# A change to a kernel

A Trainium2 kernel in Tile for eight cores. Each change is traced through the code before it is run; then its result is given, and at the end why.

## The inputs

From the reference program:

~~~python
kernel_name = 'mk_adj_resnorm_d2_adj_r2_6dec98'
~~~

The reference program's inputs, by name, type and shape, before any split over the cores:

~~~text
x: bfloat16 [32, 256, 384]
adj: bfloat16 [32, 256, 256]
L0_gnn_W_left: bfloat16 [2, 384, 384]
L0_gnn_W_right: bfloat16 [2, 384, 384]
L0_gnn_W_lin: bfloat16 [2, 384, 384]
L0_gnn_b_lin: bfloat16 [2, 384]
L0_gnn_ln_a: bfloat16 [2, 384]
L0_gnn_ln_b: bfloat16 [2, 384]
L1_gnn_Wl: bfloat16 [2, 384, 384]
L1_gnn_bl: bfloat16 [2, 384]
L1_gnn_Ws: bfloat16 [2, 384, 384]
L1_gnn_bs: bfloat16 [2, 384]
L1_gnn_Wr: bfloat16 [2, 384, 384]
L1_gnn_br: bfloat16 [2, 384]
L1_gnn_ln_w: bfloat16 [2, 384]
L1_gnn_ln_b: bfloat16 [2, 384]
~~~

## The kernel

This version passes the check below.

~~~python
import math
import concourse.tile as tile
from concourse import bass, mybir
from concourse.libnrt import PhysicalAddress, get_dma_mask_from_physical, logical_to_physical_core_id
P = 128
S = 256
D = 384
NB = 4
ORDER = (
    "0000000000000000000000000000000000000000000000000011111111110000000000111111111100000000001111111111"
    "2222222222000000000011111111112222222222000000000011111111112222222222333333333300000000001111111111"
    "2222222222333333333300000000001111111111222222222233333333330000000000111111111122222222223333333333"
    "0000000000111111111122222222223333333333000000000011111111112222222222333333333300000000001111111111"
    "2222222222333333333300000000001111111111222222222233333333330000000000111111111122222222223333333333"
    "1111111111222222222233333333331111111111222222222233333333331111111111222222222233333333331111111111"
    "22222222223333333333222222222233333333332222222222333333333333333333333333333333"
)
MANUAL = lambda ET: {ET.PE, ET.DVE, ET.Activation, ET.Pool}
BF = mybir.dt.bfloat16
F32 = mybir.dt.float32
ALU = mybir.AluOpType
ACT = mybir.ActivationFunctionType
AX = mybir.AxisListType
TEMPER = float(math.sqrt(D))
def input_shard_spec():
    eight = ("core_a", "core_b", "hbm")
    spec = {"x": (eight, None, None), "adj": (eight, None, None)}
    for nm in "lsr":
        spec[f"L1_gnn_W{nm}"] = (None, eight, None)
    return spec
def kernel(tc: tile.TileContext, ins: dict, outs: list) -> None:
    nc = tc.nc
    ET = mybir.EngineType
    out = outs[0]
    from contextlib import ExitStack
    with ExitStack() as es:
        const = es.enter_context(tc.tile_pool(name="const", bufs=1))
        stage = es.enter_context(tc.tile_pool(name="stage", bufs=2))
        work = es.enter_context(tc.tile_pool(name="work", bufs=3))
        small = es.enter_context(tc.tile_pool(name="small", bufs=8))
        psum = es.enter_context(tc.tile_pool(name="psum", bufs=8, space=bass.MemoryType.PSUM))
        def bank(shape, dt=F32):
            return psum.tile(shape, dt, tag="bank", name="bank")
        xs = [const.tile([P, 2, D], BF, name=f"x{b}") for b in range(NB)]
        adjs = [const.tile([P, 2, S], BF, name=f"adj{b}") for b in range(NB)]
        W, bc, bias3 = {}, {}, []
        def load_x(b):
            nc.sync.dma_start(out=xs[b][:], in_=ins["x"][b].rearrange("(i p) d -> p i d", p=P))
        def load_adj(b):
            nc.sync.dma_start(out=adjs[b][:], in_=ins["adj"][b].rearrange("(i p) d -> p i d", p=P))
        def load_w(name, l):
            if "left" in name or "right" in name:
                t = const.tile([P, 3, D], BF, name=f"{name}{l}")
            else:
                t = stage.tile([P, 3, D], BF, name="wstage")
            nc.sync.dma_start(out=t[:], in_=ins[name][l].rearrange("(c p) h -> p c h", p=P))
            W[name, l] = t
        def load_bc(name, l):
            t = const.tile([P, D], BF, name=f"bc_{name}{l}")
            nc.sync.dma_start(out=t[:], in_=ins[name][l].partition_broadcast(P))
            bc[name, l] = t
        load_x(0)
        load_w("L0_gnn_W_left", 0)
        load_w("L0_gnn_W_right", 0)
        load_adj(0)
        load_w("L0_gnn_W_lin", 0)
        load_bc("L0_gnn_b_lin", 0)
        load_x(1)
        load_adj(1)
        load_x(2)
        load_adj(2)
        load_x(3)
        load_adj(3)
        rows = const.tile([12, P], BF, name="rows")
        for k, nm in enumerate(("L0_gnn_ln_a", "L0_gnn_ln_b", "L1_gnn_ln_w", "L1_gnn_ln_b")):
            nc.sync.dma_start(out=rows[3 * k:3 * k + 3, :], in_=ins[nm][0].rearrange("(c p) -> c p", p=P))
        wsh = const.tile([96, 3, D], BF, name="wsh")
        for k, nm in enumerate("lrs"):
            nc.sync.dma_start(out=wsh[:, k, :], in_=ins[f"L1_gnn_W{nm}"][:].rearrange("l o h -> (l o) h"))
        load_w("L0_gnn_W_lin", 1)
        load_w("L0_gnn_W_left", 1)
        load_w("L0_gnn_W_right", 1)
        load_bc("L0_gnn_b_lin", 1)
        load_bc("L0_gnn_ln_a", 1)
        load_bc("L0_gnn_ln_b", 1)
        for l in range(2):
            t = const.tile([P, 3, D], BF, name=f"bias3{l}")
            for k, nm in enumerate("lrs"):
                nc.sync.dma_start(out=t[:, k, :], in_=ins[f"L1_gnn_b{nm}"][l].partition_broadcast(P))
            bias3.append(t)
        load_bc("L1_gnn_ln_w", 1)
        load_bc("L1_gnn_ln_b", 1)
        ones = const.tile([P, P], BF, name="ones")
        nc.vector.memset(ones[:], 1.0)
        ident = const.tile([P, P], BF, name="ident")
        nc.gpsimd.affine_select(out=ident[:], in_=ones[:], compare_op=ALU.is_equal, fill=0.0, base=0,
                                pattern=[[-1, P]], channel_multiplier=1)
        powc = const.tile([P, 4], F32, name="powc")
        nc.vector.memset(powc[:, 0:2], 0.5)
        nc.vector.memset(powc[:, 2:4], -0.5)
        hv = []
        for b in range(NB):
            t = const.tile([P, 2, 3, D + 2], BF, name=f"hv{b}")
            nc.gpsimd.memset(t[:, :, :, D:D + 2], 1.0)
            hv.append(t)
        wall = const.tile([P, 8, 864], BF, name="wall")
        everys = [const.tile([P, 7, 2 * D], BF, name=f"every{b}") for b in range(NB)]
        cols = const.tile([P, 12], F32, name="cols")
        A0, A1, AT = [None] * NB, [None] * NB, [None] * NB
        WT = {}
        def load_cols():
            pc = bank([P, 12], BF)
            nc.tensor.transpose(pc[:], rows[:], ident[0:12, 0:12])
            nc.vector.tensor_copy(cols[:], pc[:])
        def transpose_w(name, l):
            src = W[name, l]
            t = const.tile([P, 3, D], BF, name=f"T{name}{l}")
            WT[name, l] = [t[:, hc, :] for hc in range(3)]
            for hc in range(3):
                ps = bank([P, 3, P], BF)
                for oc in range(3):
                    nc.tensor.transpose(ps[:, oc, :], src[:, oc, hc * P:(hc + 1) * P], ident[:])
                dst = t[:, hc, :].rearrange("p (o q) -> p o q", o=3)
                yield
                if hc == 1:
                    nc.scalar.copy(dst, ps[:])
                else:
                    nc.vector.tensor_copy(dst, ps[:])
                yield
        def gather_w(cc):
            mine = const.tile([P, 3, 3, 96], BF, name="wmine")
            ps = bank([P, 3, 3, 96], BF)
            for k in range(3):
                for hc in range(3):
                    nc.tensor.transpose(ps[:, hc, k, :], wsh[:, k, hc * P:(hc + 1) * P], ident[0:96, 0:96])
            yield
            nc.scalar.copy(mine[:], ps[:])
            yield
            inc = cc.remote_dma_broadcast_einops(wall[:], mine[:].rearrange("p a b c -> p (a b c)"), remote_sem=cc.sems[NB],
                                                 repeat="R p f -> S p R f")
            cc.wait_inc(cc.sems[NB], inc, acquire=[wall[:]])
            for k, nm in enumerate("lrs"):
                for l in range(2):
                    WT[f"L1_gnn_W{nm}", l] = [wall[:, :, hc * 288 + k * 96 + l * 48:hc * 288 + k * 96 + l * 48 + 48] for hc in range(3)]
            yield
        def tri(out_ap, in_ap, cmp, sg):
            nc.gpsimd.affine_select(out=out_ap, in_=in_ap, compare_op=cmp, fill=0.0, base=0,
                                    pattern=[[0, 2], [-sg, P]], channel_multiplier=sg)
        def prep_adj(b):
            ps = bank([P, 4, P], BF)
            for J in range(2):
                for I in range(2):
                    nc.tensor.transpose(ps[:, 2 * J + I, :], adjs[b][:, I, J * P:(J + 1) * P], ident[:])
            yield
            at = const.tile([P, 4, P], BF, name=f"AT{b}")
            nc.vector.tensor_copy(at[:], ps[:])
            AT[b] = at
            A0[b] = const.tile([P, 6, P], BF, name=f"A0{b}")
            A1[b] = const.tile([P, 3, 2, P], BF, name=f"A1{b}")
        def prep_masks0(b):
            a0, at = A0[b], AT[b]
            dT = at[:, 0:4:3, :]
            dN = adjs[b][:].rearrange("p i (j q) -> p (i j) q", q=P)[:, 0:4:3, :]
            tri(a0[:, 0:5:4, :], dT, ALU.is_ge, 1)
            tri(a0[:, 1:6:4, :], dN, ALU.is_gt, -1)
            nc.gpsimd.tensor_copy(a0[:, 2, :], adjs[b][:, 0, P:S])
            nc.gpsimd.tensor_copy(a0[:, 3, :], at[:, 2, :])
        def prep_masks1(b):
            a1, dT = A1[b], AT[b][:, 0:4:3, :]
            tri(a1[:, 0], dT, ALU.is_gt, 1)
            tri(a1[:, 1], dT, ALU.is_gt, -1)
            tri(a1[:, 2], dT, ALU.is_equal, 1)
        def transpose_rows(b, src, scale=None, bias=None):
            hT = work.tile([P, 3, S], BF, name=f"hT{b}", bufs=2)
            ps = bank([P, 3, 2, P], BF)
            for c in range(3):
                for I in range(2):
                    nc.tensor.transpose(ps[:, c, I, :], src[:, I, c * P:(c + 1) * P], ident[:])
            yield
            pv = ps[:].rearrange("p c i q -> p c (i q)")
            if scale is None:
                nc.scalar.copy(hT[:], pv)
                yield
            else:
                for c in range(3):
                    nc.scalar.activation(hT[:, c, :], pv[:, c, :], ACT.Relu, scale=scale[:, c:c + 1], bias=bias[:, c:c + 1])
                    yield
            return hT
        def project(hT, I, wt, dst, bias=None):
            ps = bank([P, D])
            for c in range(3):
                nc.tensor.matmul(ps[:], lhsT=hT[:, c, I * P:(I + 1) * P], rhs=wt[c], start=c == 0, stop=c == 2)
            yield
            if bias is None:
                nc.scalar.copy(dst, ps[:])
            else:
                nc.vector.tensor_tensor(dst, ps[:], bias, ALU.add)
            yield
        def row_stats(srcs):
            st = small.tile([P, 2, 6], F32, name="st")
            mv = small.tile([P, 2, 2], F32, name="mv")
            for I in range(2):
                nc.vector.bn_stats(st[:, I, :], srcs[I])
            for I in range(2):
                nc.vector.bn_aggr(mv[:, I, :], st[:, I, :])
            return mv
        def pow_(dst, src, k):
            nc.gpsimd.tensor_tensor(dst, src, powc[:, 2 * k:2 * k + 2], ALU.pow)
        def neg_shift(mv, r):
            nb = small.tile([P, 2], F32, name="nb")
            nc.vector.scalar_tensor_tensor(nb[:], mv[:, :, 0], -1.0, r[:], ALU.mult, ALU.mult)
            return nb
        def normalise(ctx, r, nb):
            nz = work.tile([P, 2, D], BF, name="nz", bufs=4)
            for I in range(2):
                nc.scalar.activation(nz[:, I, :], ctx[I][:, 0:D], ACT.Identity, scale=r[:, I:I + 1], bias=nb[:, I:I + 1])
                yield
            return nz
        def shifted(res, bvec):
            bx = work.tile([P, 2, D], BF, name="bx", bufs=4)
            nc.gpsimd.tensor_tensor(bx[:], res[:], bvec[:].unsqueeze(1).to_broadcast([P, 2, D]), ALU.add)
            return bx
        def residual_norm(nz, a, bx, res, dst):
            t1 = work.tile([P, 2, D], BF, name="t1", bufs=2)
            nc.vector.tensor_tensor(t1[:], nz[:], a[:].unsqueeze(1).to_broadcast([P, 2, D]), ALU.mult)
            yield
            nc.gpsimd.tensor_tensor(t1[:], t1[:], bx[:], ALU.add)
            yield
            y = work.tile([P, 2, D], BF, name="y", bufs=2)
            nc.vector.tensor_tensor(y[:], t1[:], res[:], ALU.max)
            mv = row_stats([y[:, 0, :], y[:, 1, :]])
            ve = small.tile([P, 2], F32, name="ve")
            nc.vector.tensor_scalar(ve[:], mv[:, :, 1], 1e-5, None, ALU.add)
            yield
            r = small.tile([P, 2], F32, name="r")
            pow_(r[:], ve[:], 1)
            yield
            for I in range(2):
                nc.vector.tensor_scalar(dst[:, I, :], y[:, I, :], mv[:, I, 0:1], r[:, I:I + 1], ALU.subtract, ALU.mult)
            yield
        def l0_layer(b, l, hT):
            w = (W["L0_gnn_W_left", l], W["L0_gnn_W_right", l])
            PT = [work.tile([P, 3, S], BF, name=f"PT{k}", bufs=2) for k in range(2)]
            flat = [(k, hc) for k in range(2) for hc in range(3)]
            for g in range(3):
                ps = bank([P, 2, S])
                for k in range(2):
                    side, hc = flat[2 * g + k]
                    for oc in range(3):
                        nc.tensor.matmul(ps[:, k, :], lhsT=w[side][:, oc, hc * P:(hc + 1) * P], rhs=hT[:, oc, :], start=oc == 0, stop=oc == 2)
                yield
                if g == 0:
                    nc.scalar.copy(PT[0][:, 0:2, :], ps[:])
                elif g == 2:
                    nc.scalar.copy(PT[1][:, 1:3, :], ps[:])
                else:
                    nc.scalar.copy(PT[0][:, 2, :], ps[:, 0, :])
                    nc.vector.tensor_copy(PT[1][:, 0, :], ps[:, 1, :])
                yield
            for I in range(2):
                yield from project(hT, I, WT["L0_gnn_W_lin", l], hv[b][:, I, 0, 0:D], bc["L0_gnn_b_lin", l][:])
            um = work.tile([P, 6, P], F32, name="um", bufs=2)
            for J in range(2):
                ps = bank([P, 3, P])
                wide, lone = (PT[1], PT[0]) if J == 0 else (PT[0], PT[1])
                w0 = 1 - J
                for c in range(3):
                    nc.tensor.matmul(ps[:, w0:w0 + 2, :], lhsT=hT[:, c, J * P:(J + 1) * P], rhs=wide[:, c, :], start=c == 0, stop=c == 2)
                for c in range(3):
                    nc.tensor.matmul(ps[:, 2 * J, :], lhsT=hT[:, c, J * P:(J + 1) * P], rhs=lone[:, c, J * P:(J + 1) * P],
                                     start=c == 0, stop=c == 2)
                yield
                nc.vector.tensor_tensor(um[:, 3 * J:3 * J + 3, :], ps[:], A0[b][:, 3 * J:3 * J + 3, :], ALU.mult)
                if J == 0:
                    yield
            nc.vector.tensor_tensor(um[:, 1:5:3, :], um[:, 1:5:3, :], um[:, 0:6:5, :], ALU.add)
            yield
            E = work.tile([P, 4, P], BF, name="E", bufs=4)
            nc.scalar.activation(E[:], um[:, 1:5, :], ACT.Exp, scale=1.0 / TEMPER)
            yield
            Em = work.tile([P, 4, P], BF, name="Em")
            nc.vector.tensor_tensor(Em[:], E[:], AT[b][:], ALU.mult)
            yield
            ctx = []
            st = small.tile([P, 2, 6], F32, name="st")
            for I in range(2):
                ps = bank([P, D + 1])
                for J in range(2):
                    nc.tensor.matmul(ps[:], lhsT=Em[:, 2 * J + I, :], rhs=hv[b][:, J, 0, 0:D + 1], start=J == 0, stop=J == 1)
                ctx.append(ps)
                yield
                nc.vector.bn_stats(st[:, I, :], ps[:, 0:D])
                yield
            mv = small.tile([P, 2, 2], F32, name="mv")
            for I in range(2):
                nc.vector.bn_aggr(mv[:, I, :], st[:, I, :])
            se = small.tile([P, 2], F32, name="se")
            for I in range(2):
                nc.vector.tensor_scalar(se[:, I:I + 1], ctx[I][:, D:D + 1], 1e-10, 1e-3, ALU.add, ALU.mult)
            yield
            sg = small.tile([P, 2], F32, name="sg")
            pow_(sg[:], mv[:, :, 1], 0)
            yield
            den = small.tile([P, 2], F32, name="den")
            nc.vector.scalar_tensor_tensor(den[:], sg[:], math.sqrt(D / (D - 1.0)), se[:], ALU.mult, ALU.add)
            r = small.tile([P, 2], F32, name="r")
            nc.vector.reciprocal(r[:], den[:])
            nb = neg_shift(mv, r)
            yield
            nz = yield from normalise(ctx, r, nb)
            return nz
        def l1_layer(b, l, hT, apart=False):
            ps = bank([P, 2, S])
            for J in range(2):
                for c in range(3):
                    nc.tensor.matmul(ps[:, J, :], lhsT=hT[:, c, J * P:(J + 1) * P], rhs=hT[:, c, :],
                                     start=J == 0 and c == 0, stop=False, skip_group_check=True)
            yield
            m = small.tile([P, 2], F32, name="m")
            nc.vector.tensor_reduce(m[:], ps[:], axis=AX.X, op=ALU.max)
            dg = work.tile([P, 2, P], BF, name="dg")
            for I in range(2):
                nc.vector.tensor_scalar(dg[:, I, :], ident[:], m[:, I:I + 1], -1.0, ALU.mult, ALU.mult)
            yield
            for I in range(2):
                for k, nm in enumerate("lrs"):
                    yield from project(hT, I, WT[f"L1_gnn_W{nm}", l], hv[b][:, I, k, 0:D], bias3[l][:, k, :] if I else None)
                    if I == 0 and k == 1:
                        for J in range(2):
                            nc.tensor.matmul(ps[:, J, :], lhsT=ones[:], rhs=dg[:].rearrange("p i q -> p (i q)"), start=False, stop=J == 1,
                                             skip_group_check=True)
                        yield
                        E = work.tile([P, 4, P], BF, name="E", bufs=4)
                        nc.scalar.activation(E[:].rearrange("p (a b) c -> p a (b c)", a=2), ps[:], ACT.Exp, scale=1.0 / TEMPER)
                        yield
                if I == 0:
                    nc.gpsimd.tensor_tensor(hv[b][:, 0, :, 0:D], hv[b][:, 0, :, 0:D], bias3[l][:], ALU.add)
                    yield
                    Eo = work.tile([P, 2, P], BF, name="Eo")
                    nc.gpsimd.tensor_tensor(Eo[:], E[:, 1:3, :], AT[b][:, 1:3, :], ALU.mult)
                    yield
                    Ed = work.tile([P, 3, 2, P], BF, name="Ed")
                    nc.vector.tensor_tensor(Ed[:], E[:, 0:4:3, :].unsqueeze(1).to_broadcast([P, 3, 2, P]), A1[b][:], ALU.mult)
                    yield
            ctx = []
            st = small.tile([P, 2, 6], F32, name="st")
            mv = small.tile([P, 2, 2], F32, name="mv")
            v = small.tile([P, 2], F32, name="v")
            r = small.tile([P, 2], F32, name="r")
            for I in range(2):
                pc = bank([P, D + 2])
                for k in range(3):
                    nc.tensor.matmul(pc[:, 0:D + 1], lhsT=Ed[:, k, I, :], rhs=hv[b][:, I, k, 0:D + 1], start=k == 0, stop=False, skip_group_check=True)
                nc.tensor.matmul(pc[:, 0:D + 1], lhsT=Eo[:, 1 - I, :], rhs=hv[b][:, 1 - I, I, 0:D + 1], start=False, stop=False,
                                 skip_group_check=True)
                for J in range(2):
                    nc.tensor.matmul(pc[:, D + 1:D + 2], lhsT=E[:, 2 * J + I, :], rhs=ones[:, 0:1], start=False, stop=J == 1, skip_group_check=True)
                ctx.append(pc)
                yield
                nc.vector.bn_stats(st[:, I, :], pc[:, 0:D])
                if apart:
                    variance(v, mv, st, ctx, [I])
                    yield
                    nc.gpsimd.tensor_tensor(r[:, I:I + 1], v[:, I:I + 1], powc[:, 2:3], ALU.pow)
                yield
            if not apart:
                variance(v, mv, st, ctx, range(2))
                yield
                pow_(r[:], v[:], 1)
                yield
            nb = neg_shift(mv, r)
            yield
            nz = yield from normalise(ctx, r, nb)
            return nz
        def variance(v, mv, st, ctx, rows):
            lo, hi = rows[0], rows[-1] + 1
            sz = small.tile([P, 2, 2], F32, name="sz")
            q = small.tile([P, 2], F32, name="q")
            q2 = small.tile([P, 2], F32, name="q2")
            for I in rows:
                nc.vector.tensor_copy(sz[:, I, :], ctx[I][:, D:D + 2])
                nc.vector.bn_aggr(mv[:, I, :], st[:, I, :])
            nc.vector.scalar_tensor_tensor(q[:, lo:hi], sz[:, lo:hi, 1], 1e-10, sz[:, lo:hi, 0], ALU.mult, ALU.add)
            nc.vector.scalar_tensor_tensor(q2[:, lo:hi], q[:, lo:hi], 1e-12, q[:, lo:hi], ALU.mult, ALU.mult)
            nc.vector.tensor_tensor(v[:, lo:hi], q2[:, lo:hi], mv[:, lo:hi, 1], ALU.add)
        def last_norm(b, nz, a, bx, res, cc):
            t1 = work.tile([P, 2, D], BF, name="t1", bufs=2)
            y = work.tile([P, 2, D], BF, name="y", bufs=2)
            o = work.tile([P, 2, D], BF, name="o", bufs=2)
            st = small.tile([P, 2, 6], F32, name="st")
            mv = small.tile([P, 2, 2], F32, name="mv")
            ve = small.tile([P, 2], F32, name="ve")
            r = small.tile([P, 2], F32, name="r")
            for I in range(2):
                nc.vector.tensor_tensor(t1[:, I, :], nz[:, I, :], a[:], ALU.mult)
                nc.vector.tensor_tensor(t1[:, I, :], t1[:, I, :], bx[:, I, :], ALU.add)
                nc.vector.tensor_tensor(y[:, I, :], t1[:, I, :], res[:, I, :], ALU.max)
                nc.vector.bn_stats(st[:, I, :], y[:, I, :])
                nc.vector.bn_aggr(mv[:, I, :], st[:, I, :])
                nc.vector.tensor_scalar(ve[:, I:I + 1], mv[:, I, 1:2], 1e-5, None, ALU.add)
                yield
                nc.gpsimd.tensor_tensor(r[:, I:I + 1], ve[:, I:I + 1], powc[:, 2:3], ALU.pow)
                yield
            for I in range(2):
                nc.vector.tensor_scalar(o[:, I, :], y[:, I, :], mv[:, I, 0:1], r[:, I:I + 1], ALU.subtract, ALU.mult)
                yield
                send(cc, b, o, I)
                yield
        def batch(b, cc):
            hT = yield from transpose_rows(b, xs[b])
            yield from prep_adj(b)
            if b == 0:
                yield from transpose_w("L0_gnn_W_lin", 0)
            prep_masks0(b)
            yield
            nz = yield from l0_layer(b, 0, hT)
            if b == 0:
                load_cols()
                yield
            prep_masks1(b)
            yield
            if b == 0:
                yield from transpose_w("L0_gnn_W_lin", 1)
                yield from gather_w(cc)
            hT = yield from transpose_rows(b, nz, cols[:, 0:3], cols[:, 3:6])
            bx = shifted(xs[b], bc["L0_gnn_ln_b", 1])
            yield
            nz = yield from l0_layer(b, 1, hT)
            x1 = work.tile([P, 2, D], BF, name=f"x1{b}", bufs=1)
            yield from residual_norm(nz, bc["L0_gnn_ln_a", 1], bx, xs[b], x1)
            hT = yield from transpose_rows(b, x1)
            nz = yield from l1_layer(b, 0, hT)
            hT = yield from transpose_rows(b, nz, cols[:, 6:9], cols[:, 9:12])
            bx = shifted(x1, bc["L1_gnn_ln_b", 1])
            yield
            a = bc["L1_gnn_ln_w", 1]
            apart = b == NB - 1
            nz = yield from l1_layer(b, 1, hT, apart)
            if apart:
                yield from last_norm(b, nz, a, bx, x1, cc)
                return
            o = work.tile([P, 2, D], BF, name="o", bufs=2)
            yield from residual_norm(nz, a, bx, x1, o)
            send(cc, b, o)
            yield
        def send(cc, b, o, part=None):
            parts = range(2) if part is None else [part]
            lo, hi = parts[0] * D, (parts[-1] + 1) * D
            sem = cc.sems[b if not part else NB + 1]
            ov = out[:].rearrange("(r bb) (i p) d -> bb i p r d", r=8, p=P)
            for arm in tc.SwitchCoreId([ET.Pool, ET.SP]):
                base = arm.logical - arm.logical % 8
                phys = [logical_to_physical_core_id(base + r, arm.node_id_4 & 1, trn_type="TRN2") for r in range(8)]
                rank = arm.logical % 8
                root = PhysicalAddress.from_phys(phys[0], node_id=arm.node_id_4)
                masks = [get_dma_mask_from_physical(p, phys[0]) for p in phys]
                if rank:
                    cc.remote_dma(everys[b][:, rank - 1, lo:hi], o[:].rearrange("p i d -> p (i d)")[:, lo:hi], remote_sem=sem,
                                  pid=root.pnc, routing_id=root.rid, dma_engine_mask=masks[rank])
                else:
                    cc.wait_inc(sem, sum(m.bit_count() for m in masks[1:]), acquire=[everys[b][:, :, lo:hi]])
                    for I in parts:
                        nc.sync.dma_start(out=ov[b, I, :, 0, :], in_=o[:, I, :])
                    for I in parts:
                        nc.sync.dma_start(out=ov[b, I, :, 1:8, :], in_=everys[b][:, :, I * D:(I + 1) * D])
        with tc.collective(replica_groups=[list(range(8))], shared_outs=[wall[:]] + [e[:] for e in everys], sems=NB + 2) as cc, \
                tc.manual_schedule(engines=MANUAL(ET)):
            gens = [batch(b, cc) for b in range(NB)]
            for c in ORDER:
                print("UNIT", c, nc.next_id(), flush=True)
                next(gens[int(c)], None)
~~~

## The check

Each version is built for the chip and then run in the instruction-level simulator with its race detector on. The run must end, and the outputs must be finite and agree with the reference within bounds. A version can fail by a data race, a semaphore race, a deadlock, NaN or inf, wrong values, a read of memory that it has not written, or a refusal by the build. The simulator fills memory that was never written with NaN and refuses most reads of bytes that still belong to an earlier tile. Tile gives a tile its slot at its first write; tiles of one tag take their slots in the order in which the code first writes them, while other ready work may be reordered; a deadlock over slots is found when the kernel is built.

## Change 1, to the kernel above

~~~diff
--- before.py
+++ after.py
@@ -6,14 +6,15 @@
 S = 256
 D = 384
 NB = 4
+DVE_BIAS = ((3, 1),)
 ORDER = (
     "0000000000000000000000000000000000000000000000000011111111110000000000111111111100000000001111111111"
     "2222222222000000000011111111112222222222000000000011111111112222222222333333333300000000001111111111"
     "2222222222333333333300000000001111111111222222222233333333330000000000111111111122222222223333333333"
     "0000000000111111111122222222223333333333000000000011111111112222222222333333333300000000001111111111"
     "2222222222333333333300000000001111111111222222222233333333330000000000111111111122222222223333333333"
-    "1111111111222222222233333333331111111111222222222233333333331111111111222222222233333333331111111111"
-    "22222222223333333333222222222233333333332222222222333333333333333333333333333333"
+    "0000011111111112222222222333333333311111111112222222222333333333311111111112222222222333333333311111"
+    "1111122222222223333333333111112222222222333333333322222222223333333333222223333333333333333333333333"
 )
 MANUAL = lambda ET: {ET.PE, ET.DVE, ET.Activation, ET.Pool}
 BF = mybir.dt.bfloat16
@@ -229,11 +230,9 @@
             y = work.tile([P, 2, D], BF, name="y", bufs=2)
             nc.vector.tensor_tensor(y[:], t1[:], res[:], ALU.max)
             mv = row_stats([y[:, 0, :], y[:, 1, :]])
-            ve = small.tile([P, 2], F32, name="ve")
-            nc.vector.tensor_scalar(ve[:], mv[:, :, 1], 1e-5, None, ALU.add)
             yield
             r = small.tile([P, 2], F32, name="r")
-            pow_(r[:], ve[:], 1)
+            nc.gpsimd.scalar_tensor_tensor(r[:], mv[:, :, 1], 1e-5, powc[:, 2:4], ALU.add, ALU.pow)
             yield
             for I in range(2):
                 nc.vector.tensor_scalar(dst[:, I, :], y[:, I, :], mv[:, I, 0:1], r[:, I:I + 1], ALU.subtract, ALU.mult)
@@ -256,6 +255,12 @@
                 else:
                     nc.scalar.copy(PT[0][:, 2, :], ps[:, 0, :])
                     nc.vector.tensor_copy(PT[1][:, 0, :], ps[:, 1, :])
+                yield
+            if l == 0:
+                yield from prep_adj(b)
+                if b == 0:
+                    yield from transpose_w("L0_gnn_W_lin", 0)
+                prep_masks0(b)
                 yield
             for I in range(2):
                 yield from project(hT, I, WT["L0_gnn_W_lin", l], hv[b][:, I, 0, 0:D], bc["L0_gnn_b_lin", l][:])
@@ -283,21 +288,22 @@
             yield
             ctx = []
             st = small.tile([P, 2, 6], F32, name="st")
+            mv = small.tile([P, 2, 2], F32, name="mv")
+            se = small.tile([P, 2], F32, name="se")
             for I in range(2):
                 ps = bank([P, D + 1])
                 for J in range(2):
                     nc.tensor.matmul(ps[:], lhsT=Em[:, 2 * J + I, :], rhs=hv[b][:, J, 0, 0:D + 1], start=J == 0, stop=J == 1)
                 ctx.append(ps)
                 yield
+                if I:
+                    nc.vector.bn_aggr(mv[:, 0, :], st[:, 0, :])
+                    nc.vector.tensor_scalar(se[:, 0:1], ctx[0][:, D:D + 1], 1e-10, 1e-3, ALU.add, ALU.mult)
                 nc.vector.bn_stats(st[:, I, :], ps[:, 0:D])
-                yield
-            mv = small.tile([P, 2, 2], F32, name="mv")
-            for I in range(2):
-                nc.vector.bn_aggr(mv[:, I, :], st[:, I, :])
-            se = small.tile([P, 2], F32, name="se")
-            for I in range(2):
-                nc.vector.tensor_scalar(se[:, I:I + 1], ctx[I][:, D:D + 1], 1e-10, 1e-3, ALU.add, ALU.mult)
-            yield
+                if I:
+                    nc.vector.tensor_scalar(se[:, 1:2], ps[:, D:D + 1], 1e-10, 1e-3, ALU.add, ALU.mult)
+                    nc.vector.bn_aggr(mv[:, 1, :], st[:, 1, :])
+                yield
             sg = small.tile([P, 2], F32, name="sg")
             pow_(sg[:], mv[:, :, 1], 0)
             yield
@@ -305,7 +311,8 @@
             nc.vector.scalar_tensor_tensor(den[:], sg[:], math.sqrt(D / (D - 1.0)), se[:], ALU.mult, ALU.add)
             r = small.tile([P, 2], F32, name="r")
             nc.vector.reciprocal(r[:], den[:])
-            nb = neg_shift(mv, r)
+            nb = small.tile([P, 2], F32, name="nb")
+            nc.vector.scalar_tensor_tensor(nb[:], mv[:, :, 0], -1.0, den[:], ALU.mult, ALU.divide)
             yield
             nz = yield from normalise(ctx, r, nb)
             return nz
@@ -334,7 +341,8 @@
                         nc.scalar.activation(E[:].rearrange("p (a b) c -> p a (b c)", a=2), ps[:], ACT.Exp, scale=1.0 / TEMPER)
                         yield
                 if I == 0:
-                    nc.gpsimd.tensor_tensor(hv[b][:, 0, :, 0:D], hv[b][:, 0, :, 0:D], bias3[l][:], ALU.add)
+                    eng = nc.vector if (b, l) in DVE_BIAS else nc.gpsimd
+                    eng.tensor_tensor(hv[b][:, 0, :, 0:D], hv[b][:, 0, :, 0:D], bias3[l][:], ALU.add)
                     yield
                     Eo = work.tile([P, 2, P], BF, name="Eo")
                     nc.gpsimd.tensor_tensor(Eo[:], E[:, 1:3, :], AT[b][:, 1:3, :], ALU.mult)
@@ -345,6 +353,8 @@
             ctx = []
             st = small.tile([P, 2, 6], F32, name="st")
             mv = small.tile([P, 2, 2], F32, name="mv")
+            sz = small.tile([P, 2, 2], F32, name="sz")
+            q = small.tile([P, 2], F32, name="q")
             v = small.tile([P, 2], F32, name="v")
             r = small.tile([P, 2], F32, name="r")
             for I in range(2):
@@ -357,49 +367,47 @@
                     nc.tensor.matmul(pc[:, D + 1:D + 2], lhsT=E[:, 2 * J + I, :], rhs=ones[:, 0:1], start=False, stop=J == 1, skip_group_check=True)
                 ctx.append(pc)
                 yield
-                nc.vector.bn_stats(st[:, I, :], pc[:, 0:D])
+                rows = slice(I, I + 1) if apart else slice(0, 2)
+                nc.vector.tensor_copy(sz[:, I, :], pc[:, D:D + 2])
+                if I and not apart:
+                    nc.vector.bn_aggr(mv[:, 0, :], st[:, 0, :])
                 if apart:
-                    variance(v, mv, st, ctx, [I])
-                    yield
-                    nc.gpsimd.tensor_tensor(r[:, I:I + 1], v[:, I:I + 1], powc[:, 2:3], ALU.pow)
-                yield
-            if not apart:
-                variance(v, mv, st, ctx, range(2))
-                yield
-                pow_(r[:], v[:], 1)
-                yield
+                    nc.vector.bn_stats(st[:, I, :], pc[:, 0:D])
+                if I or apart:
+                    nc.vector.scalar_tensor_tensor(q[:, rows], sz[:, rows, 1], 1e-10, sz[:, rows, 0], ALU.mult, ALU.add)
+                if not apart:
+                    nc.vector.bn_stats(st[:, I, :], pc[:, 0:D])
+                if I or apart:
+                    nc.vector.bn_aggr(mv[:, I, :], st[:, I, :])
+                    nc.vector.scalar_tensor_tensor(q[:, rows], q[:, rows], 1e-12, q[:, rows], ALU.mult, ALU.mult)
+                    nc.vector.tensor_tensor(v[:, rows], q[:, rows], mv[:, rows, 1], ALU.add)
+                yield
+                if I or apart:
+                    nc.gpsimd.tensor_tensor(r[:, rows], v[:, rows], powc[:, 2:3] if apart else powc[:, 2:4], ALU.pow)
+                    yield
+            if apart:
+                return ctx, mv, r
             nb = neg_shift(mv, r)
             yield
             nz = yield from normalise(ctx, r, nb)
             return nz
-        def variance(v, mv, st, ctx, rows):
-            lo, hi = rows[0], rows[-1] + 1
-            sz = small.tile([P, 2, 2], F32, name="sz")
-            q = small.tile([P, 2], F32, name="q")
-            q2 = small.tile([P, 2], F32, name="q2")
-            for I in rows:
-                nc.vector.tensor_copy(sz[:, I, :], ctx[I][:, D:D + 2])
-                nc.vector.bn_aggr(mv[:, I, :], st[:, I, :])
-            nc.vector.scalar_tensor_tensor(q[:, lo:hi], sz[:, lo:hi, 1], 1e-10, sz[:, lo:hi, 0], ALU.mult, ALU.add)
-            nc.vector.scalar_tensor_tensor(q2[:, lo:hi], q[:, lo:hi], 1e-12, q[:, lo:hi], ALU.mult, ALU.mult)
-            nc.vector.tensor_tensor(v[:, lo:hi], q2[:, lo:hi], mv[:, lo:hi, 1], ALU.add)
-        def last_norm(b, nz, a, bx, res, cc):
-            t1 = work.tile([P, 2, D], BF, name="t1", bufs=2)
+        def last_norm(b, ctx, mv1, r1, a, bx, res, cc):
+            t1 = work.tile([P, 2, D], F32, name="t1f", bufs=1)
             y = work.tile([P, 2, D], BF, name="y", bufs=2)
             o = work.tile([P, 2, D], BF, name="o", bufs=2)
             st = small.tile([P, 2, 6], F32, name="st")
             mv = small.tile([P, 2, 2], F32, name="mv")
-            ve = small.tile([P, 2], F32, name="ve")
             r = small.tile([P, 2], F32, name="r")
             for I in range(2):
-                nc.vector.tensor_tensor(t1[:, I, :], nz[:, I, :], a[:], ALU.mult)
-                nc.vector.tensor_tensor(t1[:, I, :], t1[:, I, :], bx[:, I, :], ALU.add)
-                nc.vector.tensor_tensor(y[:, I, :], t1[:, I, :], res[:, I, :], ALU.max)
+                nc.vector.scalar_tensor_tensor(t1[:, I, :], ctx[I][:, 0:D], mv1[:, I, 0:1], a[:], ALU.subtract, ALU.mult)
+                yield
+            for I in range(2):
+                nc.vector.scalar_tensor_tensor(y[:, I, :], t1[:, I, :], r1[:, I:I + 1], bx[:, I, :], ALU.mult, ALU.add)
+                nc.vector.tensor_tensor(y[:, I, :], y[:, I, :], res[:, I, :], ALU.max)
                 nc.vector.bn_stats(st[:, I, :], y[:, I, :])
                 nc.vector.bn_aggr(mv[:, I, :], st[:, I, :])
-                nc.vector.tensor_scalar(ve[:, I:I + 1], mv[:, I, 1:2], 1e-5, None, ALU.add)
-                yield
-                nc.gpsimd.tensor_tensor(r[:, I:I + 1], ve[:, I:I + 1], powc[:, 2:3], ALU.pow)
+                yield
+                nc.gpsimd.scalar_tensor_tensor(r[:, I:I + 1], mv[:, I, 1:2], 1e-5, powc[:, 2:3], ALU.add, ALU.pow)
                 yield
             for I in range(2):
                 nc.vector.tensor_scalar(o[:, I, :], y[:, I, :], mv[:, I, 0:1], r[:, I:I + 1], ALU.subtract, ALU.mult)
@@ -408,11 +416,6 @@
                 yield
         def batch(b, cc):
             hT = yield from transpose_rows(b, xs[b])
-            yield from prep_adj(b)
-            if b == 0:
-                yield from transpose_w("L0_gnn_W_lin", 0)
-            prep_masks0(b)
-            yield
             nz = yield from l0_layer(b, 0, hT)
             if b == 0:
                 load_cols()
@@ -437,7 +440,7 @@
             apart = b == NB - 1
             nz = yield from l1_layer(b, 1, hT, apart)
             if apart:
-                yield from last_norm(b, nz, a, bx, x1, cc)
+                yield from last_norm(b, *nz, a, bx, x1, cc)
                 return
             o = work.tile([P, 2, D], BF, name="o", bufs=2)
             yield from residual_norm(nz, a, bx, x1, o)
~~~

### Trace

1. Hunks in order.
 - `DVE_BIAS` is added, and the tail of `ORDER` changes from 180 to 200 characters.
 - `residual_norm` drops `ve`. Pool runs `scalar_tensor_tensor(... ALU.add, ALU.pow)` on `mv`, `powc[:, 2:4]`, `r`.
 - `l0_layer` takes over `prep_adj`, the first `transpose_w` and `prep_masks0`, between the PT copies and `project`.
 - The `l0_layer` statistics are interleaved with the two context banks, one yield is gone, and `nb` comes from a divide by `den`.
 - `l1_layer` picks DVE or Pool for the bias add. `variance` is inlined with `sz` and `q`. The `apart` case returns `ctx, mv, r`.
 - `last_norm` reads the PSUM banks through a float32 `t1f` tile.
 - `batch` loses the moved calls and unpacks `*nz`.

2. Does `ORDER` still run every generator to its end? Yields for batches 1 and 2: transpose 2, first `l0_layer` 6+2+4+3+1+1+1+4+1+1+2=26, masks1 1, transpose 4, shift 1, second `l0_layer` 24, residual 5, transpose 2, `l1_layer` 1+1+8+3+6+5+1+2=27, transpose 4, shift 1, `l1_layer` 27, residual 5, send 1. That is 130. Batch 0 adds 6 (first `transpose_w`), 1 (`load_cols`) and 9 (second `transpose_w`, `gather_w`): 146. Batch 3 has 25 in its last `l1_layer` and 10 in `last_norm`: 132. Digit counts: the five unchanged lines give 170, 130, 110, 90. The new lines bring each digit to 175. All generators finish, and spare calls meet the `None` default.

3. Are names written before they are used? Batch 0 runs 50 steps first: `prep_adj` at 9, `transpose_w` 10–15, masks0 at 16, end of its first layer at 34, `load_cols` 35, second `transpose_w` 37–42, `gather_w` 43–45. `WT` and `cols` therefore exist before batch 1 starts. Within each batch `A0[b]` and `AT[b]` are filled at step 10 (16 in batch 0), ahead of `um` at 16 (22). `hT` is untouched by the moved block. Order holds.

4. Does the interleaving exceed a tag's slots and so block an in-order engine? Batches 1–3 pause at multiples of ten. Batch 0 beyond its step 45 matches their step plus 16.
 - PT, 2 slots, lives over steps 4–17 and 36–47 (batch 0: up to 23 and 52–63). Batch 1 paused at 10 with batch 0 at 60 makes two. Batch 1 reaches 20 and frees before batch 2 begins. Batch 2 at 10 and batch 1 at 40: two. Batch 3 at 10 and batch 2 at 40: two. Never three.
 - `um` lives over 16–19 or 46–49, across no pause.
 - `t1` lives over 59–61, held at pause 60 by one batch at a time. Over 125–127 there is no pause. `y` spans 61–63 and 127–129, no pause (in batch 3's `last_norm` 125–131, held at pause 130 with the other batches finished).
 - `dg` (3 slots) is held at 70 and 100: batch 1 at 100 with batch 2 at 70, two.
 - `Eo` and `Ed` (3 slots) are held at 80 and 110, in batch 0 at 100 and 130: at most two. `Em` is held at 20 and 50: at most two.
 - The build therefore sees no slot cycle from these.

5. PSUM has eight banks under tag `bank`. Per batch at most two live at once: `ps` plus a `project` bank, or two contexts. Four batches give eight. `prep_adj` in its new place comes after the PT banks are read, so it holds one. In the `apart` case both contexts live until the first `last_norm` loop, and nothing else of batch 3 opens a bank then. Closed.

6. SBUF bytes per partition. Const: 129,920, with about 32 of padding for `hv`. Stage: 4,608. Work before: hT 12,288, nz 6,144, bx 6,144, t1 3,072, y 3,072, PT 6,144, um 6,144, E 4,096, Em 3,072, dg 1,536, Eo 1,536, Ed 4,608, x1 6,144, o 3,072, in all 67,072. `t1f` adds 2·384·4=3,072. Small is now 512 for `st` and ten tags of 256, 3,072; `ve` and `q2` went. The sum is about 207,776 against 212,992, the 208 KiB that the Trainium skill's SBUF page gives after the descriptor scratch. It fits by about 5 KiB.

7. L0 statistics: at I=1 `mv[:, 0]` and `se[:, 0:1]` are written, then `st[:, 1]`, `se[:, 1:2]`, `mv[:, 1]`. Both columns precede `sg`. The new `nb` is (mean·−1)/den, equal to the old −mean·(1/den). `den` is nonzero through `se`.

8. L1 without `apart`: at I=0 only `sz[:, 0]` and `st[:, 0]`. At I=1, `rows` is 0:2, and `sz`, `q`, `mv` 0 and 1, and `v` are all filled before Pool's power. With `apart`, each trip fills its own column. `q·1e-12·q` overwrites `q` at identical addresses, the old `q2` value. Every read has a writer.

9. `last_norm` arguments: `*nz` supplies `ctx`, `mv1`, `r1` in signature order. (ctx−mean)·a, then ·r1 + bx, is algebraically the removed normalise, multiply and add. Only one tensor input is PSUM (`ctx`), within the limit of one per VectorE instruction on the Trainium skill's PSUM page. Two SBUF inputs all start at partition 0. The in-place `max` on `y` covers the same elements.

10. Is the Pool form legal? Operands are `mv`, `powc` and `r`, all SBUF, so Pool meets no PSUM. Add then power gives (var+1e-5)^−0.5 with `powc[:, 2:4]` at −0.5, shapes [P,2] or [P,1]. Pool power was already used through `tensor_tensor`. The Trainium skill does not say whether Pool takes this three-operand form, nor whether DVE takes `ALU.divide` in it; nothing printed refuses either. The DVE bias add for (3,1) reads SBUF alone.

11. Sends: `send`, its semaphores and parts are unaltered. `o` keeps two slots, freed by the DMAs in batch order.

12. Weighing: no fault found. The riskiest new access is Pool's `scalar_tensor_tensor` with power, whose operands are all SBUF and written by the earlier `bn_aggr` and `memset`. The riskiest schedule point is PT's two slots, closed by batch 1 reaching step 20 before batch 2 starts. The forecast is a pass, the remaining doubt being a refusal by the build.

Verdict before the run: it passes the check (chance of passing: 80 in 100).

### Result

The version was refused by the build.

~~~text
ValueError: I-747: Engine Pool is invalid for TensorScalarPtr instruction. Must be DVE. A scalar_tensor_tensor runs only on the Vector engine (DVE), and the compiler refuses the program. Use nc.vector.scalar_tensor_tensor
~~~

## Trying a fix

The message says that `scalar_tensor_tensor` (its TensorScalarPtr instruction) runs only on DVE and that the build met one on engine Pool. Change 1 introduced two such calls: `nc.gpsimd.scalar_tensor_tensor(...)` on `r[:]` in `residual_norm`, and the one on `r[:, I:I + 1]` in `last_norm`. Each fused the old DVE add of 1e-5 into the Pool power. The message names no line, but both calls have the refused form, so both must go. A repair can supply variance plus 1e-5 to a power that Pool accepts. The passing kernel did this with a DVE `tensor_scalar` into `ve`, then a Pool `tensor_tensor` with `ALU.pow`. Moving the fused call to DVE would need a power there, which no printed passing line shows, so the two-instruction form is used.

~~~diff
--- before.py
+++ after.py
@@ -231,7 +231,9 @@
             nc.vector.tensor_tensor(y[:], t1[:], res[:], ALU.max)
             mv = row_stats([y[:, 0, :], y[:, 1, :]])
+            ve = small.tile([P, 2], F32, name="ve")
+            nc.vector.tensor_scalar(ve[:], mv[:, :, 1], 1e-5, None, ALU.add)
             yield
             r = small.tile([P, 2], F32, name="r")
-            nc.gpsimd.scalar_tensor_tensor(r[:], mv[:, :, 1], 1e-5, powc[:, 2:4], ALU.add, ALU.pow)
+            pow_(r[:], ve[:], 1)
             yield
             for I in range(2):
@@ -394,4 +396,5 @@
         def last_norm(b, ctx, mv1, r1, a, bx, res, cc):
             t1 = work.tile([P, 2, D], F32, name="t1f", bufs=1)
+            ve = small.tile([P, 2], F32, name="ve")
             y = work.tile([P, 2, D], BF, name="y", bufs=2)
             o = work.tile([P, 2, D], BF, name="o", bufs=2)
@@ -407,6 +410,7 @@
                 nc.vector.bn_stats(st[:, I, :], y[:, I, :])
                 nc.vector.bn_aggr(mv[:, I, :], st[:, I, :])
-                yield
-                nc.gpsimd.scalar_tensor_tensor(r[:, I:I + 1], mv[:, I, 1:2], 1e-5, powc[:, 2:3], ALU.add, ALU.pow)
+                nc.vector.tensor_scalar(ve[:, I:I + 1], mv[:, I, 1:2], 1e-5, None, ALU.add)
+                yield
+                nc.gpsimd.tensor_tensor(r[:, I:I + 1], ve[:, I:I + 1], powc[:, 2:3], ALU.pow)
                 yield
             for I in range(2):
~~~

No `scalar_tensor_tensor` remains on Pool, and both restored forms stood in the passing kernel. The yields are unchanged, so `ORDER` still ends all generators. Tag `ve` adds 256 bytes per partition, taking the traced total of 207,776 to 208,032 of about 212,800. The refusal may have hidden a later fault: the DVE divide by `den`, or the new schedule with `t1f` and long-lived banks, has not yet been run. The counts in the trace speak against a slot deadlock. Chance of passing: 81 in 100.

The patched version stopped with an error in the simulator.

~~~text
concourse.bass_interp.WorkerFailure: Worker process crashed during simulation: 1 (exit code 1), 2 (exit code 1), 3 (exit code 1), 4 (exit code 1), 5 (exit code 1), 6 (exit code 1), 7 (exit code 1), 8 (exit code 1)
Worker 1 raised NotImplementedError: DVE TensorScalarPtr out=[dt.float32@nb_342_set:[[2, 128], [1, 2]]] in=[dt.float32@mv_317_set:[[4, 128], [2, 2]], -1, dt.float32@den_338_set:[[2, 128], [1, 2]]] op0=AluOpType.mult reverse0=False op1=AluOpType.divide reverse1=False apply_transpose=False is_tensor_scalar_addr=False is_scalar_tensor_tensor=True is_tensor_tensor_scan=False negate_second_output=False  update:S[DVE_88]+=2 layer=timed_kernel: divide has no VectorE implementation on trn2 (neuron-cc rejects it); use GpSimd
(The other workers' errors are in this exception's `raised`, and on stderr.)
~~~

### A second try, on top of the first

The run shows that the first fault is gone: the build let the program through, and a second fault that the refusal hid now shows in the simulator. All eight workers crashed; only worker 1's error is printed. It names a DVE TensorScalarPtr with output `nb_342`, inputs `mv_317`, -1 and `den_338`, `op0` mult and `op1` divide, and says that divide has no VectorE implementation on trn2. That is the line `nc.vector.scalar_tensor_tensor(nb[:], mv[:, :, 0], -1.0, den[:], ALU.mult, ALU.divide)` in `l0_layer`, which change 1 put in place of `neg_shift(mv, r)`. It is the only `ALU.divide` in the kernel. A repair needs -mean/den without a DVE divide. The `reciprocal` just before already gives `r` as 1/den, so `neg_shift` supplies it by two multiplies, as the passing kernel did.

~~~diff
--- before.py
+++ after.py
@@ -314,6 +314,5 @@
             r = small.tile([P, 2], F32, name="r")
             nc.vector.reciprocal(r[:], den[:])
-            nb = small.tile([P, 2], F32, name="nb")
-            nc.vector.scalar_tensor_tensor(nb[:], mv[:, :, 0], -1.0, den[:], ALU.mult, ALU.divide)
+            nb = neg_shift(mv, r)
             yield
             nz = yield from normalise(ctx, r, nb)
~~~

`neg_shift` allocates `nb` under the same tag and size and uses only multiplies, so the space total stays at 208,032 bytes and no yield moves. Tile orders its read of `r` after the `reciprocal`. The crash came in a first-layer instruction, so later code has hardly been simulated: the new `l1_layer` statistics and the float32 path of `last_norm` could still hide a fault. Their operations are add, multiply, subtract and max, and every read has a writer. Chance of passing: 88 in 100.

The patched version passed the check.

The run confirms that the patched version builds, ends and agrees with the reference in the simulator; it was not run on a chip. The patch cures both faults. It gives up the fused Pool add and power, and the `nb` taken straight from `den`; the rest of the change stays. The last forecast's "Their operations are add, multiply, subtract and max" is false: `bn_stats`, `bn_aggr`, copies and the Pool `ALU.pow` are there too. No other place to mend shows.

## Why change 1 failed

Two rules decide the case, and both come from the messages: `scalar_tensor_tensor` belongs to DVE alone, and on trn2 VectorE has no divide. Memory and shapes play no part in either. Before the change both held: each `scalar_tensor_tensor` was on `nc.vector`, Pool took its powers through `tensor_tensor`, and `neg_shift` multiplied by the `reciprocal`. The second rule was reached only when the first no longer stopped the build.

On a chip. The build refuses this version, so no program exists and nothing reaches a chip.

The trace in hindsight. Step 10 went wrong. It asked "Is the Pool form legal?" and closed with "nothing printed refuses either", leaning on "Pool power was already used through `tensor_tensor`". That shows that Pool can do the power in one instruction kind; it says nothing of a different kind carrying a scalar and a tensor. The same sentence let the DVE divide through, and step 7 checked only its algebra. Absence of a refusal was treated as acceptance, twice.

The printed kernel gave a warning short of proof. Every `scalar_tensor_tensor` in it, in `neg_shift`, `den` and `variance`, is on `nc.vector`. Every Pool power is a `tensor_tensor` on a tile that DVE wrote first: `mv`, `v` or `ve`. No engine instruction of it divides; it takes a `reciprocal` and multiplies.

Step 12 called the Pool form the riskiest access but rested on its operands being in SBUF and already written, which leaves the engine open, and it did not weigh the divide. Its "no fault found" is therefore false. The counts of step 2 hold: 130, 146 and 132 yields.

To carry over. When a change fuses two instructions, moves one to another engine or brings in a new ALU function, check that this very pair of instruction kind and function is allowed on that engine; the same function in another instruction does not show it. `scalar_tensor_tensor` is DVE only, and VectorE has no divide on trn2: take the reciprocal and multiply.
